# A change to a kernel

A Trainium2 kernel in raw Bass for eight cores. Each change is traced through the code before it is run; then its result is given, and at the end why.

## The inputs

From the reference program:

~~~python
kernel_name = 'mk_macaron_d1_jaxref_2048_02b817'
def setup_inputs(seed: int = 0):
    np.random.seed(seed)
    _w = jnp.asarray
    def _L0_attn_setup():
        import jax, jax.numpy as jnp
        import numpy as np
        HIDDEN = 2048
        NUM_HEADS = 16
        HEAD_DIM = 128
        WINDOW = 1024
        ROPE_THETA = 10000.0
        B, L = (1, 4096)
        def _apply_rotary(x, cos, sin):
            d2 = x.shape[-1] // 2
            x1, x2 = (x[..., :d2], x[..., d2:])
            return jnp.concatenate([x1 * cos - x2 * sin, x2 * cos + x1 * sin], axis=-1)
        key = jax.random.key(seed)
        k0, k1, k2, k3, k4 = jax.random.split(key, 5)
        s = 1.0 / np.sqrt(HIDDEN)
        return {'hidden_states': jax.random.normal(k0, (B, L, HIDDEN), dtype=jnp.float32), 'wq': jax.random.normal(k1, (HIDDEN, NUM_HEADS * HEAD_DIM), dtype=jnp.float32) * s, 'wk': jax.random.normal(k2, (HIDDEN, NUM_HEADS * HEAD_DIM), dtype=jnp.float32) * s, 'wv': jax.random.normal(k3, (HIDDEN, NUM_HEADS * HEAD_DIM), dtype=jnp.float32) * s, 'wo': jax.random.normal(k4, (NUM_HEADS * HEAD_DIM, HIDDEN), dtype=jnp.float32) * s}
    _L0_attn_in = _L0_attn_setup()
    def _L0_ffn_setup():
        import jax, jax.numpy as jnp
        import numpy as np
        TOP_K = 2
        SCALING = 32.0 / 16.0
        key = jax.random.key(seed)
        k1, k2, k3, k4 = jax.random.split(key, 4)
        B, S, D = (4, 2048, 2048)
        E, R = (8, 16)
        x = jax.random.normal(k1, (B, S, D), dtype=jnp.float32)
        gate_w = jax.random.normal(k2, (E, D), dtype=jnp.float32) * 0.02
        lora_A = jax.random.normal(k3, (E, R, D), dtype=jnp.float32) * 0.02
        lora_B = jax.random.normal(k4, (E, D, R), dtype=jnp.float32) * 0.02
        return {'x': x, 'gate_w': gate_w, 'lora_A': lora_A, 'lora_B': lora_B}
    _L0_ffn_in = _L0_ffn_setup()
    _d = {
        "L0_attn_hidden_states": _L0_attn_in["hidden_states"],
        "L0_attn_wq": _L0_attn_in["wq"],
        "L0_attn_wk": _L0_attn_in["wk"],
        "L0_attn_wv": _L0_attn_in["wv"],
        "L0_attn_wo": _L0_attn_in["wo"],
        "L0_ffn_gate_w": _L0_ffn_in["gate_w"],
        "L0_ffn_lora_A": _L0_ffn_in["lora_A"],
        "L0_ffn_lora_B": _L0_ffn_in["lora_B"],
    }
    _x0 = _d["L0_attn_hidden_states"]
    _d["L0_attn_hidden_states"] = jax.random.normal(jax.random.fold_in(jax.random.key(seed), 1), (4, 4096, 2048), dtype=_x0.dtype)
    del _x0
    return _d
~~~

## The kernel

This version passes the check below. Parts that the changes do not touch are left out, as marked.

~~~python
import numpy as np
import ml_dtypes
import concourse.bass as bass
import concourse.mybir as mybir
from concourse.bass_utils import run_bass_kernel_spmd
from concourse.bass import AP
from collections import namedtuple
from contextlib import ExitStack
F32 = mybir.dt.float32
BF16 = mybir.dt.bfloat16
U8 = mybir.dt.uint8
U32 = mybir.dt.uint32
# ... lines 13 to 15 left out
BSZ, SEQ, D = 4, 4096, 2048
# ... lines 17 to 42 left out
def _host_prepare(x, wq, wk, wv, wo, gate_w, lora_A, lora_B):
    r_, c_ = np.arange(128)[:, None], np.arange(128)[None, :]
    gA = np.ascontiguousarray(
        np.concatenate([np.asarray(gate_w).T.astype(np.float32, copy=False),
                        np.asarray(lora_A).reshape(ER, D).T.astype(np.float32, copy=False)],
                       axis=1).reshape(NCH, 128, GAW).transpose(1, 0, 2).reshape(128, NCH * GAW))
    bstack = np.ascontiguousarray(
        np.asarray(lora_B).transpose(0, 2, 1).reshape(ER, D).astype(np.float32, copy=False))
    shared = dict(wq=np.asarray(wq, np.float32), wk=np.asarray(wk, np.float32),
                  wv=np.asarray(wv, np.float32), wo=np.asarray(wo, np.float32),
                  gA=gA, bstack=bstack, ident=bf(np.eye(128)),
                  m_c=bf(np.where(c_ <= r_, 0.0, NEG)),
                  m_sel=(c_ > r_).astype(np.uint8),
                  m_wt=bf(r_ > c_), m_ct=bf(r_ <= c_))
    x = np.asarray(x, np.float32)
    in_maps = []
    for b in range(BSZ):
        for r in range(2):
            R = ROLES[r]
            t0 = FIRST[r] - R.OFF
            xe = np.zeros((MAXT, 128, D), np.float32)
            xe[0:R.NT] = x[b, t0 * 128:(t0 + R.NT) * 128].reshape(R.NT, 128, D)
            c2, s2 = _rope_tables(t0 * 128 + np.arange(MAXT * 128))
            in_maps.append(dict(shared, x_ext=xe, c2=c2, s2=s2,
                                role=np.array([[r]], np.uint32)))
    return in_maps
SEMS = (
    "ld_id", "ld_cst", "ld_tmp", "eps", "ld_tab", "ld_ga", "ld_bs", "ld_x0", "ld_x1", "ld_x2", "ld_x3", "ld_x4",
    "ld_s0", "ld_s1", "ld_s2", "ld_s3", "cast_w", "ld_wv3", "ld_wq0", "ld_wq1", "ld_wq2",
    "cast_qa", "cast_qd", "cast_o", "ld_wo0", "ld_wo1", "ld_wo2", "ld_wo3",
    "ld_un0", "ld_un1", "ld_u0", "ld_u1", "ld_c0", "ld_c1", "ld_qs0", "ld_qs1", "ld_os0", "ld_os1",
    "ld_k0", "ld_k1", "ld_k2", "ld_k3", "ld_v0", "ld_v1", "ld_v2", "ld_v3",
    "st_k0", "st_k1", "st_k2", "st_v0", "st_v1", "st_v2", "st_v3",
    "st_c", "st_un0", "st_un1", "st_un2", "st_un3", "st_un4",
    "st_q0", "st_q1", "st_o0", "st_o1", "st_y0", "st_y1",
    "x_mm", "x_ev", "t_xn", "t_un", "t_k0", "t_k1", "t_k2", "t_q0", "t_q1", "t_q2", "t_q3",
# ... lines 79 to 85 stand in the diff
)
Sems = namedtuple("Sems", SEMS)
class Kern:
    def __init__(self, nc, ctx):
        self.nc = nc
        dt = lambda n, s, d, k: nc.dram_tensor(n, s, d, kind=k).ap()
        self.roled = dt("role", [1, 1], U32, "ExternalInput")
        self.xd = dt("x_ext", [MAXT, 128, D], F32, "ExternalInput")
        self.wqd = dt("wq", [D, D], F32, "ExternalInput")
        self.wkd = dt("wk", [D, D], F32, "ExternalInput")
        self.wvd = dt("wv", [D, D], F32, "ExternalInput")
        self.wod = dt("wo", [D, D], F32, "ExternalInput")
        self.gAd = dt("gA", [128, NCH * GAW], F32, "ExternalInput")
        self.bsd = dt("bstack", [ER, D], F32, "ExternalInput")
        self.c2d = dt("c2", [128, MAXT * 64], F32, "ExternalInput")
        self.s2d = dt("s2", [128, MAXT * 64], F32, "ExternalInput")
        self.idd = dt("ident", [128, 128], BF16, "ExternalInput")
        self.mcd = dt("m_c", [128, 128], BF16, "ExternalInput")
        self.seld = dt("m_sel", [128, 128], U8, "ExternalInput")
        self.mwtd = dt("m_wt", [128, 128], BF16, "ExternalInput")
        self.mctd = dt("m_ct", [128, 128], BF16, "ExternalInput")
        self.yd = dt("y", [MAXQ, 128, D], F32, "ExternalOutput")
        self.kTd = dt("kT_s", [MAXT, 128, D], BF16, "Internal")
        self.vs = dt("v_s", [MAXT, 128, D], BF16, "Internal")
        self.cTd = dt("cT_s", [MAXQ, 128, ER], BF16, "Internal")
        self.unTs = dt("unT_s", [MAXQ, 128, D], BF16, "Internal")
# ... lines 112 to 123 left out
        self.s2_sb = tab[:, MAXT * 64:2 * MAXT * 64]
        self.cu = [tab[:, 2048 + 128 * j:2176 + 128 * j] for j in range(2)]
        self.uq = [tab[:, 1024 * j:1024 * j + 1024].bitcast(F32) for j in range(2)]
        self.gA_sb = sb("gA_sb", [128, NCH * GAW], BF16)
        self.bs_sb = sb("bs_sb", [128, D], BF16)
        self.w1 = sb("w1", [128, NCH * D], BF16)
        self.w2 = sb("w2", [128, NCH * D], BF16)
        self.xu = two("xu", [128, D], F32)
        wk = sb("work", [128, 24064], BF16)
        v = lambda a, n: wk[:, a:a + n]
        self.unT = [v(2048 * j, 2048) for j in range(G)]
        self.xn = [v(10240 + 2048 * j, 2048) for j in range(2)]
        self.xnT = v(14336, 2048)
        self.k_sb = [v(16384 + 512 * j, 512) for j in range(4)]
        self.rt_a = [v(18432 + 1024 * j, 512) for j in range(2)]
        self.rt_b = [v(18944 + 1024 * j, 512) for j in range(2)]
        self.v_sb = [v(20480 + 512 * j, 512) for j in range(4)]
        self.kT = [v(22528 + 512 * j, 512) for j in range(3)]
        self.xw = [self.w2[:, 4096 * j:4096 * j + 4096].bitcast(F32) for j in range(1, 4)]
        self.stage = [self.w2[:, 16384 + 4096 * j:20480 + 4096 * j].bitcast(F32) for j in range(4)]
        self.pT = [v(PTW * j, PTW) for j in range(PTB)]
        self.p = [v(20480, 1024), v(21504, 1024), v(6912, 1024)]
        self.p += [self.xu[1][:, 512 * j:512 * j + 512].bitcast(BF16) for j in range(2)]
        self.xk = [self.xu[0][:, 512 * j:512 * j + 512].bitcast(BF16) for j in range(2)]
        self.xv = [self.xu[0][:, 1024 + 512 * j:1536 + 512 * j].bitcast(BF16) for j in range(2)]
        self.wqs = [self.xu[0][:], self.xu[1][:], v(12288, 4096).bitcast(F32)]
# ... lines 150 to 155 stand in the diff
        self.q_sb = [v(16384 + 512 * j, 512) for j in range(4)]
        self.x3 = v(16384, 2048)
        self.x3T = v(18432, 2048)
        self.o_sb = [v(22528 + 512 * j, 512) for j in range(3)]
        self.eps = sb("eps_sb", [128, 1], F32)
        self.stat = two("stat", [128, 24], F32)
        self.mv = two("mv", [128, 2], F32)
        self.lnv = two("lnv", [128, 1], F32)
        self.warm = sb("warm", [128, 1], F32)
        self.rstd = two("rstd", [128, 1], F32)
        self.nmr = sb("nmr", [128, 1], F32)
        self.top = sb("top", [128, 8], F32)
        self.nt0 = sb("nt0", [128, 1], F32)
        self.gden = sb("gden", [128, 1], F32)
        self.grd = sb("grd", [128, 1], F32)
        self.p8 = sb("p8", [128, 8], F32)
        self.pm8 = sb("pm8", [128, 8], F32)
        self.g_sb = sb("g_sb", [128, GAW], F32)
        self.ch = sb("ch", [128, ER], BF16)
        self.chT = sb("chT", [128, 128], BF16)
        self.nm = sb("nm", [128, 4], F32)
        self.sums = sb("sums", [128, 16], F32)
        self.rcp = sb("rcp", [128, 16], F32)
        self.ps = ctx.enter_context(nc.psum_tensor("ps_all", [128, 4096], F32))
        self.S = Sems(*[ctx.enter_context(nc.semaphore(n)) for n in SEMS])
        S = self.S
# ... lines 182 to 195 left out
        self.st_y = (S.st_y0, S.st_y1)
# ... lines 197 to 205 left out
    def x(self, f):
        return self.xw[f - 2] if 2 <= f < G else self.xu[f % 2][:]
# ... lines 208 to 254 left out
    return [u[0:1], u[1:2], u[2:3], u[3:4]] if d >= 2 else [[], u[0:1], u[1:2], []]
def v_unit(R, t, qd):
    if t < G:
        return 4 * G + qd * G + t
    if t < R.NT - 4:
        return 8 * t + 4 + qd
    return 8 * (R.NT - 4) + 16 + 4 * qd + (t - (R.NT - 4))
def v_order(R, t, qd):
    if t < G:
        return qd * G + t
    if t < R.NT - 4:
        return 4 * t + qd
    return 4 * (R.NT - 4) + 4 * qd + (t - (R.NT - 4))
def kv_bank(r):
    return r % 3 if r < 4 * G else r % 6
def count(n, d, k):
    return len(range(d, n, k))
def tx(f):
    return 2 * f - 1 if f else 0
def tu(f):
    return 2 * f + 2 if f < G - 1 else 2 * G - 1
def ln1(f):
    return 2 * f if f else 1
def ln2(R, f):
    return 2 * f + 3 if f < R.NT - 1 else 2 * R.NT
def masked(R, a):
# ... lines 281 to 286 stand in the diff
    full = e >= 8
    kv = list(range(e - 7, e + 1)) if full else list(range(0, e + 1))
    return ph, e, kv, full
def last_use(R, m):
    ph, t = divmod(m, R.NT)
    return ph * R.NQ + min(t + 8, R.NT - 1) - R.OFF
def tp_slots(R):
    return range(8 * (R.NQ - 1), 8 * (R.NQ + 1) + 4)
def two_banks(R, n):
    return len(tile_of(R, n // 8)[2]) > 4
def tp_wide(R, k):
    return len([n for n in tp_slots(R)[:k] if two_banks(R, n)])
def p_slot(K, R, n):
    tp = tp_slots(R)
    if n < tp[0]:
        return K.p[n % 5], K.t_p[n % 5], n // 5
    if n in tp:
        return K.p[(n - tp[0]) % 3], None, None
    k = n - tp[-1] - 1
    return K.p[k % 3], K.t_r[k % 3], k // 3
def p_free(e, K, R, n):
    tp = tp_slots(R)
    _, sem, k = p_slot(K, R, n)
    if n in tp:
        j = n - tp[0]
        if j < 3:
# ... lines 313 to 336 left out
def pe_gate(e, K, F, bank, xnT):
    S = K.S
# ... lines 339 to 341 left out
    i.then_inc(S.g_mm, 1)
def pe_c(e, K, F, bank):
    S = K.S
# ... lines 345 to 351 left out
    S = K.S
# ... lines 353 to 360 left out
def pe_t(e, K, n, src, ln):
    S = K.S
    e.wait_ge(S.ln_ap, ln)
# ... lines 364 to 376 left out
    S = K.S
# ... lines 378 to 384 left out
    S = K.S
# ... lines 386 to 410 left out
    S = K.S
# ... lines 412 to 481 left out
    S = K.S
# ... lines 483 to 497 left out
def region(K, n):
    return K.ps[:, (n % 2) * 1024:(n % 2) * 1024 + 1024]
def pe_scores(e, K, R, a, h):
    S = K.S
# ... lines 502 to 522 left out
    if j >= 0 and h in (1, 2):
        e.wait_ge(S.x3_ev, 2 * j + h)
# ... lines 525 to 551 left out
    S = K.S
# ... lines 553 to 577 left out
    S = K.S
# ... lines 579 to 599 left out
    S = K.S
# ... lines 601 to 616 left out
            if h in (5, 7):
                pe_av(e, K, R, a, h // 2 - 2)
def pe_o(e, K, R, i, qd, c0, c1):
    S = K.S
    g, quad = 4 * i + qd, 2 * (R.NQ + i)
    if c0 == 0:
        e.wait_ge(K.ld_wo[qd], 64)
        if g < 2:
            p_evicted(e, K, R, len(tp_slots(R)))
        if g >= 2:
            e.wait_ge(S.o_add, g - 1)
        if g >= 9:
            e.wait_ge(S.y_add, 4 * R.NT + g - 8)
    if c0 == 0 and qd == 0:
        e.wait_ge(K.ld_os[i % 2], 16 * (i // 2 + 1))
        o_left(e, K, quad)
    for c in range(c0, c1):
        if c == 12 and qd == 0:
            o_left(e, K, quad + 1)
        m = e.matmul(K.bank(5 + g % 2), K.oT[i % 2][:, c * 128:(c + 1) * 128],
                     K.w(K.w1, qd, c), start=(c == 0), stop=False)
    if c1 == NCH:
        if qd == 0:
            e.wait_ge(K.ld_c[i % 2], 16 * (i // 2 + 1))
        e.matmul(K.bank(5 + g % 2), K.cu[i % 2], K.bs_sb[:, qd * 512:(qd + 1) * 512],
                 start=False, stop=True).then_inc(S.o_mm, 1)
# ... lines 643 to 648 stand in the diff
                     K.x3[:, (8 * x + c) * 128:(8 * x + c + 1) * 128], K.id_sb[:],
                     start=True, stop=True)
    m.then_inc(S.x3_mm, 1)
# ... lines 652 to 658 stand in the diff
                     K.gA_sb[:, c * GAW:(c + 1) * GAW], start=(c == 0), stop=(c == NCH - 1))
    i.then_inc(S.g_mm, 1)
def pe_c_b(e, K, R, j, n):
    S = K.S
    region_free(e, K, R, n)
    e.wait_ge(S.g_ch, R.NT + j + 1)
    e.matmul(region(K, n + 1)[:, 0:128], K.ch[:], K.id_sb[:],
             start=True, stop=True).then_inc(S.c_mm, 1)
def pe_y_b(e, K, R, j, s):
    S = K.S
    n = 4 * j + s
    if s == 0:
        e.wait_ge(S.c_ev, R.NT + j + 1)
    e.wait_ge(S.o_add, min(n + 8, 4 * R.NQ))
    if n >= 2:
        e.wait_ge(S.y_add, 4 * R.NT + n - 1)
    pe_y(e, K, s, 6 - s % 2)
def pe_phase_b2(e, K, R):
    S = K.S
    for i in range(R.NQ + 4):
        a = R.NQ + i
        att = i < R.NQ
        o2, o1 = 0 <= i - 2 < R.NQ, 0 <= i - 1 < R.NQ
        y4, f3 = 0 <= i - 4 < R.NQ, 0 <= i - 3 < R.NQ
        for h in range(8):
            n = 8 * a + h
            if att:
                pe_scores(e, K, R, a, h)
            pe_p(e, K, R, n - 2)
            c0, c1, c2 = (9, 11, 16) if h % 2 else (0, 2, 9)
            if h < 6 and o2:
                pe_o(e, K, R, i - 2, 1 + h // 2, c0, c1)
            if f3 and h < 2:
# ... lines 692 to 698 stand in the diff
            if h == 6 and o1:
                pe_o(e, K, R, i - 1, 0, 0, 4)
            if h == 6 and f3:
                pe_c_b(e, K, R, i - 3, n)
            if h == 6 and o1:
                pe_o(e, K, R, i - 1, 0, 4, 10)
            if h == 7 and o1:
# ... lines 706 to 711 stand in the diff
                pe_av(e, K, R, a, h // 2 - 2)
def dve_bn(e, K, L, xu, q):
    e.bn_stats(K.stat[L % 2][:, 6 * q:6 * q + 6],
               xu[:, q * 512:(q + 1) * 512]).then_inc(K.S.ln_st, 1)
def dve_aggr(e, K, L):
    S = K.S
    e.wait_ge(S.ln_st, 4 * L + 4)
    e.bn_aggr(K.mv[L % 2][:], K.stat[L % 2][:]).then_inc(S.ln_var, 1)
def dve_apply(e, K, L, xu, out):
    dve_aggr(e, K, L)
    e.wait_ge(K.S.ln_rstd, L + 1)
    e.tensor_scalar(out, xu, K.mv[L % 2][:, 0:1], K.rstd[L % 2][:, 0:1],
                    ALU.subtract, ALU.mult).then_inc(K.S.ln_ap, 1)
def dve_ln1(e, K, f):
    S = K.S
    K.x_landed(e, f)
    for q in range(4):
        dve_bn(e, K, ln1(f) - 1, K.x(f), q)
    if 1 <= f <= G:
        e.wait_ge(S.x_mm, 4 * tx(f - 1) + 4)
    elif f > G:
        e.wait_ge(S.t_xn, 16 * (f - G))
    dve_apply(e, K, ln1(f) - 1, K.x(f), K.xn[0])
def dve_ln2(e, K, R, f):
    S = K.S
    if 1 <= f <= G:
# ... lines 738 to 741 left out
def dve_top(e, K, own, lg):
    own.inc(e.max(K.top[:], lg))
    own.last(e)
    e.tensor_single_scalar(K.nt0[:], K.top[:, 0:1], -1.0, ALU.mult).then_inc(K.S.g_top, 1)
def dve_gates(e, K, own, F, lg, hh):
    S = K.S
    e.wait_ge(S.g_ex, F + 1)
    own.inc(e.scalar_tensor_tensor(K.pm8[:], lg, K.top[:, 1:2], K.p8[:], ALU.is_ge, ALU.mult,
                                   accum_out=K.gden[:, 0:1]))
    own.last(e)
    own.inc(e.reciprocal(K.grd[:], K.gden[:]))
    own.last(e)
    if F >= 1:
        e.wait_ge(S.c_mm, F)
    c8 = K.pm8[:]
    cbc = AP(c8.tensor, c8.offset, [list(c8.ap[0]), [1, 8], [0, 16]])
    e.scalar_tensor_tensor(K.ch[:].rearrange("p (x r) -> p x r", x=8),
                           hh.rearrange("p (x r) -> p x r", x=8), K.grd[:, 0:1], cbc,
                           ALU.mult, ALU.mult).then_inc(S.g_ch, 1)
def dve_gates_a(e, K, own, f):
    e.wait_ge(K.S.g_mm, f + 1)
    dve_top(e, K, own, K.bank(6, 0, 8))
    dve_gates(e, K, own, f, K.bank(6, 0, 8), K.bank(6, 8, GAW))
def dve_y(e, K, R, f, s):
    S = K.S
    e.wait_ge(S.y_mm, 4 * f + s + 1)
    x = K.x(f)[:, s * 512:(s + 1) * 512]
    e.tensor_add(x, x, K.bank(7 - s % 2)).then_inc(S.y_add, 1)
    e.wait_ge(S.y_add, 4 * f + s + 1)
    dve_bn(e, K, ln2(R, f) - 1, K.x(f), s)
def dve_y_out(e, K, R, j, s):
# ... lines 773 to 781 stand in the diff
    off = t * 64
    csl, ssl = K.c2_sb[:, off:off + 64], K.s2_sb[:, off:off + 64]
    cbc = AP(csl.tensor, csl.offset, [list(csl.ap[0]), [0, 4], [0, 2], [1, 64]])
    sbc = AP(ssl.tensor, ssl.offset, [list(ssl.ap[0]), [0, 4], [0, 2], [1, 64]])
    rot = AP(src.tensor, src.offset + 64, [list(src.ap[0]), [128, 4], [-64, 2], [1, 64]])
    x4 = lambda v: v.rearrange("p (h x j) -> p h x j", h=4, x=2)
    half = lambda v, x: AP(v.tensor, v.offset + 64 * x, [list(v.ap[0]), [128, 4], [1, 64]])
    ta, tb = K.rt_a[r % 2], K.rt_b[r % 2]
    e.tensor_tensor(x4(ta), x4(src), cbc, ALU.mult).then_inc(S.rope_t, 1)
    e.tensor_tensor(x4(tb), rot, sbc, ALU.mult).then_inc(S.rope_t, 1)
    e.wait_ge(S.rope_t, 3 * r + 2)
    e.tensor_tensor(half(src, 0), half(ta, 0), half(tb, 0), ALU.add).then_inc(S.rope_t, 1)
    e.tensor_tensor(half(src, 1), half(ta, 1), half(tb, 1), ALU.subtract).then_inc(S.rope, 1)
def dve_rope_k(e, K, R, t, qd):
    e.wait_ge(K.S.ld_tab, 32)
    e.wait_ge(K.S.kv_ev, k_unit(R, t, qd) + 1)
    r = k_order(t, qd)
    dve_rope(e, K, r, t, K.k_sb[r % 4])
def dve_front(e, K, R, own, f):
    dve_gates_a(e, K, own, f)
    dve_ln1(e, K, f + 1)
    for s in range(4):
        dve_y(e, K, R, f, s)
    dve_ln2(e, K, R, f)
WQBUF = (0, 1, 2, 0, 1, 2, 0, 1, 2, 0, 1, 0, 1, 0, 1, 0)
def wq_before(j):
    same = [i for i in range(j) if WQBUF[i] == WQBUF[j]]
    return same[-1] if same else None
def cast_wq(e, K, R, j):
    qd, g = divmod(j, 4)
# ... lines 812 to 869 left out
    S = K.S
# ... lines 871 to 882 left out
    S = K.S
# ... lines 884 to 887 left out
    S = K.S
# ... lines 889 to 907 left out
                dve_rcp(e, K, 2 * a - 1)
            if h == 7:
                dve_rcp(e, K, 2 * a)
def dve_o(e, K, R, i, qd):
    S = K.S
    g = 4 * i + qd
    if i < 2 and qd == 0:
        for sem in K.cast_q:
            e.wait_ge(sem, 8)
    if i == 1 and qd == 0:
        for j in (3, 4):
            e.wait_ge(K.t_p[j], 16 * count(tp_slots(R)[0], j, 5))
    if i >= 2:
        e.wait_ge(S.y_add, 4 * R.NT + g - 7)
    e.wait_ge(S.o_mm, g + 1)
    e.wait_ge(K.ld_u[g % 2], 16 * (g // 2 + 1))
    xu = K.xu[i % 2]
    e.tensor_add(xu[:, qd * 512:(qd + 1) * 512], K.uq[g % 2],
                 K.bank(5 + g % 2)).then_inc(S.o_add, 1)
    e.wait_ge(S.o_add, g + 1)
    dve_bn(e, K, 2 * R.NT + i, xu, qd)
def dve_ln3(e, K, R, j):
    S = K.S
    L = 2 * R.NT + j
    e.wait_ge(S.ln_st, 4 * L + 4)
    e.bn_aggr(K.mv[L % 2][:], K.stat[L % 2][:]).then_inc(S.ln_ag, 1)
# ... lines 934 to 939 stand in the diff
        a = R.NQ + i
        att = i < R.NQ
        o2 = 0 <= i - 2 < R.NQ
        y4, f3 = 0 <= i - 4 < R.NQ, 0 <= i - 3 < R.NQ
        for h in range(8):
            if att:
                dve_max(e, K, R, a, h)
            dve_p(e, K, R, 8 * a + h - 2)
            if h % 2 == 0 and o2:
                dve_o(e, K, R, i - 2, h // 2)
            if h == 6 and o2:
                dve_ln3(e, K, R, i - 2)
            if h == 3 and i <= R.NQ:
# ... lines 953 to 960 stand in the diff
            if h == 5 and f3:
# ... lines 962 to 967 stand in the diff
    e.activation(K.lnv[L % 2][:], K.mv[L % 2][:, 1:2], AF.Ln,
                 bias=K.eps[:, 0:1]).then_inc(S.ln_as, 1)
    e.wait_ge(S.ln_as, L + 1)
    e.activation(K.rstd[L % 2][:], K.lnv[L % 2][:, 0:1], AF.Exp,
                 scale=-0.5).then_inc(S.ln_rstd, 1)
def act_gex(e, K, F, lg):
    S = K.S
    e.wait_ge(S.g_top, F + 1)
    if F >= 1:
        e.wait_ge(S.g_ch, F)
    e.activation(K.p8[:], lg, AF.Exp, bias=K.nt0[:, 0:1]).then_inc(S.g_ex, 1)
def act_c(e, K, R, F, src):
    S = K.S
    e.wait_ge(S.c_mm, F + 1)
    if F >= 1:
        e.wait_ge(S.y_mm, 4 * F)
    if min(F, R.NT) > R.OFF:
        e.wait_ge(S.st_c, 16 * (min(F, R.NT) - R.OFF))
    e.activation(K.chT[:], src, AF.Copy).then_inc(S.c_ev, 1)
def act_k(e, K, R, t, qd):
    S = K.S
    r, o = k_unit(R, t, qd), k_order(t, qd)
    if o >= 4:
        e.wait_ge(K.t_k[(o - 4) % 3], 16 * ((o - 4) // 3 + 1))
    e.wait_ge(S.kv_mm, r + 1)
    e.activation(K.k_sb[o % 4], K.bank(kv_bank(r)), AF.Copy).then_inc(S.kv_ev, 1)
def act_v(e, K, R, t, qd):
    S = K.S
# ... lines 996 to 1004 left out
def load_piece(e, K, j):
    wd = K.wkd if j < 16 else K.wvd
    qd, g = divmod(j % 16, 4)
    e.dma_start(out=K.stage[stage_slot(j)].rearrange("p (c w) -> p c w", c=4),
                in_=wd[g * 512:(g + 1) * 512, qd * 512:(qd + 1) * 512].rearrange(
                    "(c p) w -> p c w", p=128)).then_inc(K.ld_s[stage_slot(j)], 16)
def act_cast(e, K, R, j0, j1):
    S = K.S
    for j in range(j0, j1):
        w = K.w1 if j < 16 else K.w2
        qd, g = divmod(j % 16, 4)
        e.wait_ge(K.ld_s[stage_slot(j)], 16 * stage_count(j))
        if 18 <= j < 24:
            e.wait_ge(S.ln_ap, ln2(R, 2 + (j - 18) // 2))
        e.activation(w[:, qd * 8192 + g * 2048:qd * 8192 + g * 2048 + 2048],
                     K.stage[stage_slot(j)], AF.Copy).then_inc(S.cast_w, 1)
        nxt = j + 4 if j < 20 else (j + 2 if 22 <= j < 26 else None)
        if nxt is not None:
            e.wait_ge(S.cast_w, j + 1)
            load_piece(e, K, nxt)
def act_t(e, K, n, out):
    S = K.S
    for q in range(4):
        e.wait_ge(S.x_mm, 4 * n + q + 1)
        e.activation(out[:, q * 512:(q + 1) * 512], K.bank(3 + (4 * n + q) % 3),
                     AF.Copy).then_inc(S.x_ev, 1)
def act_tx(e, K, f):
# ... lines 1032 to 1041 stand in the diff
    act_gex(e, K, 0, K.bank(6, 0, 8))
    act_c(e, K, R, 0, K.bank(6, 256, 384))
    act_tx(e, K, 1)
    act_cast(e, K, R, 0, 1)
    act_rstd(e, K, ln2(R, 0) - 1)
    act_gex(e, K, 1, K.bank(6, 0, 8))
    act_cast(e, K, R, 1, 2)
    for d in range(G):
        f, (u, v, w, z), j = d + 1, places(d), 4 * d + 2
        for t, qd in u:
            act_k(e, K, R, t, qd)
        if f < G:
            act_c(e, K, R, f, K.bank(6, 256, 384))
            act_rstd(e, K, ln1(f + 1) - 1)
        act_cast(e, K, R, j, j + 1)
        act_t(e, K, tu(d), K.unT[d])
        act_cast(e, K, R, j + 1, j + 2)
        for t, qd in v:
            act_k(e, K, R, t, qd)
        if f + 1 < G:
            act_tx(e, K, f + 1)
        act_cast(e, K, R, j + 2, j + 3)
        if f < G:
            act_rstd(e, K, ln2(R, f) - 1)
        for t, qd in w:
            act_k(e, K, R, t, qd)
# ... lines 1068 to 1115 left out
    S = K.S
# ... lines 1117 to 1124 left out
def act_exp(e, K, R, a, h):
    S = K.S
# ... lines 1127 to 1131 left out
    e.activation(p[:, 0:w], K.ps[:, (n % 2) * 1024:(n % 2) * 1024 + w], AF.Exp,
                 bias=K.nm[:, n % 4:n % 4 + 1],
# ... lines 1134 to 1138 left out
    S = K.S
# ... lines 1140 to 1146 left out
    S = K.S
# ... lines 1148 to 1160 left out
        e.wait_ge(K.st_v[d], 16 * R.NT)
    for k in range(4):
        act_q(e, K, R, 0, k)
    for a in range(R.NQ):
        q = a + 1 < R.NQ
        for h in range(8):
            act_p(e, K, R, 8 * a + h - 2)
            act_exp(e, K, R, a, h)
            if h % 2 == 1 and q:
                act_q(e, K, R, a + 1, h // 2)
            if h == 3 and a >= 1:
                act_av(e, K, R, 2 * a - 1)
            if h == 7:
                act_av(e, K, R, 2 * a)
def act_nm3(e, K, R, j):
    S = K.S
    L = 2 * R.NT + j
    act_rstd(e, K, L)
    e.wait_ge(S.ln_rstd, L + 1)
    if j >= 1:
        e.wait_ge(S.x3_ap, j)
    e.activation(K.nmr[:], K.mv[L % 2][:, 0:1], AF.Copy,
                 scale=K.rstd[L % 2][:, 0:1]).then_inc(S.ln_nm, 1)
def act_ln3(e, K, R, j):
    S = K.S
    L = 2 * R.NT + j
# ... lines 1187 to 1193 stand in the diff
    e.wait_ge(S.x3_mm, 2 * j + x + 1)
    if j >= 1:
        e.wait_ge(S.g_mm, R.NT + j)
    e.activation(K.x3T[:, x * 1024:(x + 1) * 1024], region(K, n + 1), AF.Copy).then_inc(S.x3_ev, 1)
def act_phase_b2(e, K, R):
    S = K.S
    for i in range(R.NQ + 3):
        a = R.NQ + i
        att = i < R.NQ
        o2 = 0 <= i - 2 < R.NQ
# ... lines 1204 to 1210 stand in the diff
                if i >= 4:
                    e.wait_ge(S.g_ch, R.NT + i - 3)
                e.activation(K.g_sb[:], region(K, n + 1)[:, 0:GAW], AF.Copy).then_inc(S.g_cp, 1)
            if h == 6 and f3:
                act_c(e, K, R, R.NT + i - 3, region(K, n + 1)[:, 0:128])
            act_p(e, K, R, n - 2)
            if att:
                act_exp(e, K, R, a, h)
            if h == 3 and i <= R.NQ:
                act_av(e, K, R, 2 * a - 1)
            if h == 4 and f3:
                act_gex(e, K, R.NT + i - 3, K.g_sb[:, 0:8])
            if h == 6 and o2:
                act_nm3(e, K, R, i - 2)
                act_ln3(e, K, R, i - 2)
            if h == 7 and att:
                act_av(e, K, R, 2 * a)
def cast_piece(e, K, j):
    qd, g = divmod(j, 4)
    e.dma_start(out=K.wob[qd][:, g * 4:(g + 1) * 4, :],
                in_=K.wod[g * 512:(g + 1) * 512, qd * 512:(qd + 1) * 512].rearrange(
                    "(c p) w -> p c w", p=128)).then_inc(K.S.cast_o, 16)
def load_wv3(e, K, g):
    o = 3 * 8192 + g * 2048
    e.dma_start(out=K.w2[:, o:o + 2048].rearrange("p (c w) -> p c w", c=4),
                in_=K.wvd[g * 512:(g + 1) * 512, 1536:2048].rearrange("(c p) w -> p c w", p=128)
                ).then_inc(K.S.ld_wv3, 16)
def load_wo(e, K, R, n):
    j, x = divmod(n, 4)
    if n == 0:
        e.wait_ge(K.S.cast_o, 256)
    if x == 0:
        e.wait_ge(K.S.q_mm, 4 * (R.NQ - 1) + j + 1)
    o = j * 8192 + x * 2048
    e.dma_start(out=K.w1[:, o:o + 2048].rearrange("p (c w) -> p c w", c=4),
                in_=K.wob[j][:, x * 4:(x + 1) * 4, :]).then_inc(K.ld_wo[j], 16)
def pool_st_k(e, K, t, qd):
    o = k_order(t, qd)
    e.wait_ge(K.t_k[o % 3], 16 * (o // 3 + 1))
    e.dma_start(out=K.kTd[t][:, qd * 512:(qd + 1) * 512], in_=K.kT[o % 3]).then_inc(K.st_k[o % 3], 16)
def pool_st_v(e, K, R, t, qd):
    o = v_order(R, t, qd)
    e.wait_ge(K.S.kv_ev, v_unit(R, t, qd) + 1)
    e.dma_start(out=K.vs[t][:, qd * 512:(qd + 1) * 512], in_=K.v_sb[o % 4]).then_inc(K.st_v[o % 4], 16)
def pool_st_c(e, K, R, f):
    if f >= R.OFF:
        e.wait_ge(K.S.c_ev, f + 1)
        e.dma_start(out=K.cTd[f - R.OFF], in_=K.chT[:]).then_inc(K.S.st_c, 16)
def pool_st_un(e, K, R, f):
    if f >= R.OFF:
        if f < G:
            e.wait_ge(K.S.x_ev, 4 * tu(f) + 4)
# ... lines 1263 to 1273 stand in the diff
    e.dma_start(out=K.s2_sb, in_=K.s2d[:]).then_inc(S.ld_tab, 16)
    for d in range(G):
        u = stage_units(d)
        if d + 1 < G:
            pool_st_c(e, K, R, d + 1)
        pool_st_un(e, K, R, d)
        for t, qd in u:
            pool_st_k(e, K, t, qd)
    for d in range(G, G + 3):
        for t, qd in stage_units(d):
            pool_st_k(e, K, t, qd)
    e.wait_ge(S.cast_w, 28)
    for g in range(4):
        load_wv3(e, K, g)
    for qd in range(4):
        f = G + qd // 2
        for t in range(G):
            if qd % 2 == 0 and t == 2:
                pool_st_c(e, K, R, f)
            pool_st_v(e, K, R, t, qd)
            if qd % 2 == 1 and t == 2:
                pool_st_un(e, K, R, f)
    j = 0
    for t in range(G, R.NT):
        f = t + 2
        pool_st_k(e, K, t, 0)
# ... lines 1300 to 1331 left out
def pool_k_load(e, K, R, m):
    S = K.S
    ph, t = divmod(m, R.NT)
# ... lines 1335 to 1346 left out
def pool_v_load(e, K, R, m):
    S = K.S
    ph, t = divmod(m, R.NT)
# ... lines 1350 to 1364 left out
def pool_mask(e, K, R, n):
    S = K.S
    a, h = divmod(n, 8)
    ph, et, kv, full = tile_of(R, a)
    p_landed(e, K, R, n)
    if full:
        pT = K.pT[n % PTB]
        e.tensor_tensor(pT[:, 1024:1152], pT[:, 896:1024], K.mwt_sb[:], ALU.mult).then_inc(S.pm, 1)
        e.tensor_tensor(pT[:, 896:1024], pT[:, 896:1024], K.mct_sb[:], ALU.mult).then_inc(S.pm, 1)
# ... lines 1374 to 1377 left out
def pool_st_o(e, K, quad):
    o_left(e, K, quad)
    i, j = divmod(quad, 2)
    e.dma_start(out=K.oTd[i][:, j * 512:(j + 1) * 512], in_=K.o1T[j]).then_inc(K.st_o[j], 16)
def pool_qT(e, K, R, i):
    S = K.S
# ... lines 1384 to 1404 left out
    S = K.S
# ... lines 1406 to 1412 left out
    S = K.S
    e.wait_ge(S.ld_cst, 64)
    plan = ring_loads(R)
    for a in range(R.NQ):
        for h in range(8):
            if 8 * a + h >= 2:
                pool_mask(e, K, R, 8 * a + h - 2)
            if h == 0 and a >= 2:
                pool_st_o(e, K, 2 * a - 3)
            if h == 1 and a == R.NQ - 1:
                pool_qT(e, K, R, 0)
            if h == 2:
                for m in plan[a]:
                    pool_k_load(e, K, R, m)
                pool_st_q(e, K, a, 2)
            if h == 4:
                for m in plan[a]:
                    pool_v_load(e, K, R, m)
                pool_st_q(e, K, a, 3)
            if h == 5 and a >= 1:
                pool_st_o(e, K, 2 * a - 2)
            if a == R.NQ - 2 and h == 7:
                pool_tmp(e, K, R)
            if a == R.NQ - 2 and h in (3, 5, 7):
                load_wo(e, K, R, h // 2 - 1)
            if a == R.NQ - 1 and h < 6:
                load_wo(e, K, R, 3 + h)
# ... lines 1440 to 1446 stand in the diff
        e.wait_ge(S.o_mm, 4 * (i - 1))
    if i == 0:
        e.wait_ge(S.q_mm, 4 * R.NQ)
    e.wait_ge(S.st_o0, 16 * (i + 1))
    e.wait_ge(S.st_o1, 16 * (i + 1))
    e.dma_start(out=K.oT[i % 2][:, 0:1024], in_=K.oTd[i]).then_inc(K.ld_os[i % 2], 16)
def pool_phase_b2(e, K, R):
    S = K.S
    plan = ring_loads(R)
    for i in range(R.NQ + 4):
        a = R.NQ + i
        att = i < R.NQ
        for h in range(8):
            if 8 * a + h - 2 < 16 * R.NQ:
                pool_mask(e, K, R, 8 * a + h - 2)
            if h == 0 and i == 0:
                pool_st_o(e, K, 2 * R.NQ - 3)
            if h == 0 and i == 1:
                pool_st_o(e, K, 2 * R.NQ - 1)
            if h == 1 and i + 1 < R.NQ:
                pool_qT(e, K, R, i + 1)
            if h == 2 and att:
                for m in plan[a]:
                    pool_k_load(e, K, R, m)
            if h == 4 and att:
                for m in plan[a]:
                    pool_v_load(e, K, R, m)
            if h == 5 and i == 0:
                pool_st_o(e, K, 2 * R.NQ - 2)
            if i == 0 and h < 6:
                load_wo(e, K, R, 9 + h)
            if i == 1 and h == 0:
                load_wo(e, K, R, 15)
            if h == 1 and i == 1:
# ... lines 1481 to 1490 stand in the diff
    e.dma_start_transpose(out=out.rearrange("p (c q) -> p c q", c=nb), in_=in_).then_inc(sem, 16)
def sp_k(e, K, t, qd):
    o = k_order(t, qd)
    e.wait_ge(K.S.rope, o + 1)
    if o >= 3:
        e.wait_ge(K.st_k[o % 3], 16 * (o // 3))
    sp_t(e, K.kT[o % 3], K.k_sb[o % 4], 4, K.t_k[o % 3])
def sp_xn(e, K, f):
    S = K.S
    e.wait_ge(S.ln_ap, ln1(f))
    if f >= 1:
        e.wait_ge(S.g_mm, f)
    sp_t(e, K.xnT, K.xn[0], NCH, S.t_xn)
def sp_x(e, K, R, f):
    if f < 2:
        e.wait_ge(K.S.ln_ap, ln2(R, f))
        e.dma_start(out=K.xu[f][:], in_=K.xd[6 - f]).then_inc(K.ld_x[f], 16)
    elif f + 2 < R.NT:
        e.wait_ge(K.S.ln_ap, ln2(R, f))
        e.dma_start(out=K.x(f), in_=K.xd[f + 2]).then_inc(K.ld_x[f % 2], 16)
def sp_xw(e, K, f):
    e.dma_start(out=K.x(f), in_=K.xd[f]).then_inc(K.ld_xw[f - 2], 16)
def sp_un(e, K, R, f):
    S = K.S
    sp_x(e, K, R, f)
    e.wait_ge(S.ln_ap, ln2(R, f))
    e.wait_ge(S.kv_mm, v_unit(R, f - G, 3) + 1)
# ... lines 1518 to 1528 stand in the diff
    for j in range(1, 4):
        load_piece(e, K, j)
    e.wait_ge(S.ld_s3, 16)
    sp_xw(e, K, 3)
    for dst, src in ((K.mc_sb, K.mcd), (K.sel_sb, K.seld),
                     (K.mwt_sb, K.mwtd), (K.mct_sb, K.mctd)):
        e.dma_start(out=dst[:], in_=src[:]).then_inc(S.ld_cst, 16)
    e.wait_ge(S.cast_w, 4)
    sp_xw(e, K, 4)
    for d in range(G):
        if d == 4:
            sp_xn(e, K, G)
        for t, qd in stage_units(d):
            sp_k(e, K, t, qd)
        if d == 0:
            sp_x(e, K, R, 1)
        if d == 2:
            sp_x(e, K, R, 0)
    for d in range(G, G + 3):
        for t, qd in stage_units(d):
            sp_k(e, K, t, qd)
    for f in (G, G + 1):
        sp_xn(e, K, f + 1)
        sp_un(e, K, R, f)
    for t in range(G, R.NT):
        f = t + 2
        if f + 1 < R.NT:
            sp_xn(e, K, f + 1)
        for qd in range(4):
            sp_k(e, K, t, qd)
        if f < R.NT:
            sp_un(e, K, R, f)
        if f == R.NT - 1:
            sp_wq(e, K, R, 0)
            sp_wq(e, K, R, 1)
def sp_wq(e, K, R, j):
    S = K.S
# ... lines 1566 to 1568 left out
    elif b < 2:
        e.wait_ge(S.ln_ap, 2 * R.NT)
    else:
        e.wait_ge(S.t_xn, 16 * (R.NT - G))
        e.wait_ge(S.t_un, 16 * (R.NT - G))
        e.wait_ge(S.g_mm, R.NT)
    qd, g = divmod(j, 4)
# ... lines 1576 to 1579 left out
    S = K.S
# ... lines 1581 to 1589 left out
    S = K.S
# ... lines 1591 to 1600 left out
    S = K.S
# ... lines 1602 to 1611 left out
    S = K.S
# ... lines 1613 to 1617 left out
    S = K.S
# ... lines 1619 to 1627 left out
    S = K.S
# ... lines 1629 to 1649 left out
    S = K.S
# ... lines 1651 to 1658 left out
    S = K.S
# ... lines 1660 to 1666 left out
    S = K.S
# ... lines 1668 to 1690 left out
        program(ROLES[0])
    with e.Else():
        program(ROLES[1])
def build():
    nc = bass.Bass("TRN2", target_bir_lowering=False)
    with ExitStack() as ctx:
        K = Kern(nc, ctx)
        blk = ctx.enter_context(nc.Block())
        @blk.tensor
        def _(e):
            def program(R):
                pe_phase_a(e, K, R)
                pe_phase_b1(e, K, R)
                pe_phase_b2(e, K, R)
            each_role(e, K, program)
        @blk.vector
        def _(e):
            def program(R):
                own = Count(K.S.g_dv)
                dve_phase_a(e, K, R, own)
                dve_phase_b1(e, K, R)
                dve_phase_b2(e, K, R, own)
            each_role(e, K, program)
        @blk.scalar
        def _(e):
            def program(R):
# ... lines 1717 to 1722 stand in the diff
            def program(R):
# ... lines 1724 to 1729 stand in the diff
            def program(R):
# ... lines 1731 to 1736 stand in the diff
           L0_attn_wo, L0_ffn_gate_w, L0_ffn_lora_A, L0_ffn_lora_B):
    x = np.asarray(L0_attn_hidden_states, np.float32)
    in_maps = _host_prepare(x, L0_attn_wq, L0_attn_wk, L0_attn_wv, L0_attn_wo,
                            L0_ffn_gate_w, L0_ffn_lora_A, L0_ffn_lora_B)
    nc = build()
    res = run_bass_kernel_spmd(nc, in_maps, core_ids=list(range(8)))
    out = np.empty((BSZ, SEQ, D), np.float32)
    for c in range(8):
        b, row0, n = own_rows(c)
        y = np.asarray(res.results[c]["y"], np.float32).reshape(MAXQ * 128, D)
        out[b, row0:row0 + n, :] = y[0:n]
    return out
~~~

## The check

Each version is built for the chip and then run in the instruction-level simulator with its race detector on. The run must end, and the outputs must be finite and agree with the reference within bounds. A version can fail by a data race, a semaphore race, a deadlock, NaN or inf, wrong values, a read of memory that it has not written, or a refusal by the build. The simulator fills memory that was never written with NaN and refuses most reads of bytes that still belong to an earlier tile.

## Change 1, to the kernel above

~~~diff
--- before.py
+++ after.py
@@ -79,7 +79,7 @@
     "t_p0", "t_p1", "t_p2", "t_p3", "t_p4", "t_r0", "t_r1", "t_r2",
     "o_t0", "o_t1", "o_t2",
     "p_mm5", "p_mm6", "p_ev5", "p_ev6",
-    "ln_st", "ln_ag", "ln_var", "ln_as", "ln_rstd", "ln_nm", "ln_ap", "x3_ap", "x3_mm", "x3_ev",
+    "ln_st", "ln_ag", "ln_var", "ln_as", "ln_rstd", "ln_nm", "ln_ap", "x3_ap", "x3_mm", "x3_ev", "x3_apd", "x3_evd",
     "g_mm", "g_cp", "g_dv", "g_top", "g_ex", "g_pm", "g_ch", "c_mm", "c_ev", "y_mm", "y_add",
     "kv_mm", "kv_ev", "rope_t", "rope", "q_mm", "q_ev", "o_mm", "o_add",
     "s_mm", "a_sel", "a_max", "a_exp", "pm", "a_rcp", "av_mm", "av_ev", "av_t",
@@ -150,6 +150,8 @@
         self.q2T = [v(7936 + 512 * j, 512) for j in range(2)]
         self.o1T = [v(8960 + 512 * j, 512) for j in range(2)]
         self.ys = [v(7936 + 1024 * j, 1024).bitcast(F32) for j in range(2)]
+        self.yl = self.ys + [v(20480 + 1024 * j, 1024).bitcast(F32) for j in range(2)]
+        self.yl += [v(1024 * j, 1024).bitcast(F32) for j in range(4)]
         self.unTB = [v(10240 + 2048 * j, 2048) for j in range(2)]
         self.oT = self.unTB
         self.qT = [v(14336 + 1024 * j, 1024) for j in range(2)]
@@ -281,6 +283,13 @@
     b1 = max(0, min(a, R.NQ) - max(0, 8 - R.OFF))
     b2 = max(0, a - R.NQ - max(0, 8 - R.OFF))
     return 8 * (b1 + b2)
+def y_place(K, R, n):
+    j, s = divmod(n, 4)
+    if j < R.NQ - 2:
+        return K.ys[s % 2], n // 2
+    if j == R.NQ - 2:
+        return K.yl[s], n // 2 if s < 2 else 0
+    return K.yl[4 + s], 0
 def tile_of(R, a):
     ph, i = divmod(a, R.NQ)
     e = i + R.OFF
@@ -643,6 +652,8 @@
 def pe_x3(e, K, R, j, x, n):
     S = K.S
     e.wait_ge(S.x3_ap, j + 1)
+    if j == R.NQ - 1 and x == 1:
+        e.wait_ge(S.x3_apd, 1)
     region_free(e, K, R, n)
     for c in range(8):
         m = e.matmul(region(K, n + 1)[:, c * 128:(c + 1) * 128],
@@ -652,7 +663,11 @@
 def pe_gate_b(e, K, R, j, n):
     S = K.S
     region_free(e, K, R, n)
-    e.wait_ge(S.x3_ev, 2 * j + 2)
+    if j < R.NQ - 1:
+        e.wait_ge(S.x3_ev, 2 * j + 2)
+    else:
+        e.wait_ge(S.x3_ev, 2 * j + 1)
+        e.wait_ge(S.x3_evd, 1)
     out = region(K, n + 1)[:, 0:GAW]
     for c in range(NCH):
         i = e.matmul(out, K.x3T[:, c * 128:(c + 1) * 128],
@@ -692,7 +707,7 @@
                 pe_x3(e, K, R, i - 3, h, n)
             if f3 and h == 2:
                 pe_gate_b(e, K, R, i - 3, n)
-            if y4 and h in (1, 3, 5):
+            if y4 and h in (1, 3, 5) and i != R.NQ + 2:
                 pe_y_b(e, K, R, i - 4, h // 2 + 1)
             if h < 6 and o2:
                 pe_o(e, K, R, i - 2, 1 + h // 2, c1, c2)
@@ -706,6 +721,9 @@
                 pe_o(e, K, R, i - 1, 0, 10, 16)
             if h == 7 and f3:
                 pe_y_b(e, K, R, i - 3, 0)
+            if h == 7 and i == R.NQ + 1:
+                for s in range(1, 4):
+                    pe_y_b(e, K, R, R.NQ - 2, s)
             if h in (1, 3) and i <= R.NQ:
                 pe_av(e, K, R, a - 1, h // 2 + 2)
             if h in (5, 7) and att:
@@ -773,9 +791,10 @@
     S = K.S
     F, n = R.NT + j, 4 * j + s
     e.wait_ge(S.y_mm, 4 * F + s + 1)
-    if n >= 2:
-        e.wait_ge(K.st_y[n % 2], 16 * (n // 2))
-    e.tensor_add(K.ys[n % 2], K.xu[j % 2][:, s * 512:(s + 1) * 512],
+    out, before = y_place(K, R, n)
+    if before:
+        e.wait_ge(K.st_y[n % 2], 16 * before)
+    e.tensor_add(out, K.xu[j % 2][:, s * 512:(s + 1) * 512],
                  K.bank(6 - s % 2)).then_inc(S.y_add, 1)
 def dve_rope(e, K, r, t, src):
     S = K.S
@@ -934,6 +953,20 @@
     e.wait_ge(S.ln_ag, j + 1)
     e.tensor_single_scalar(K.mv[L % 2][:, 0:1], K.mv[L % 2][:, 0:1], -1.0,
                            ALU.mult).then_inc(S.ln_var, 1)
+def dve_ln3_last(e, K, R):
+    S = K.S
+    j = R.NQ - 1
+    L = 2 * R.NT + j
+    e.wait_ge(S.ln_nm, j + 1)
+    e.wait_ge(S.x3_mm, 2 * j)
+    e.tensor_scalar(K.x3[:, 1024:2048], K.xu[j % 2][:, 1024:2048], K.rstd[L % 2][:, 0:1],
+                    K.nmr[:, 0:1], ALU.mult, ALU.add).then_inc(S.x3_apd, 1)
+def dve_x3_last(e, K, R, n):
+    S = K.S
+    j = R.NQ - 1
+    e.wait_ge(S.x3_mm, 2 * j + 2)
+    e.wait_ge(S.g_mm, R.NT + j)
+    e.tensor_copy(K.x3T[:, 1024:2048], region(K, n + 1)).then_inc(S.x3_evd, 1)
 def dve_phase_b2(e, K, R, own):
     S = K.S
     for i in range(R.NQ + 4):
@@ -953,8 +986,10 @@
                 dve_rcp(e, K, 2 * a - 1)
             if h == 7 and att:
                 dve_rcp(e, K, 2 * a)
-            if h in (1, 3, 5) and y4:
+            if h in (1, 3, 5) and y4 and i != R.NQ + 2:
                 dve_y_out(e, K, R, i - 4, h // 2 + 1)
+            if h == 1 and i == R.NQ + 2:
+                dve_x3_last(e, K, R, 8 * a + h)
             if h == 3 and f3:
                 e.wait_ge(S.g_cp, i - 2)
                 dve_top(e, K, own, K.g_sb[:, 0:8])
@@ -962,6 +997,10 @@
                 dve_gates(e, K, own, R.NT + i - 3, K.g_sb[:, 0:8], K.g_sb[:, 8:GAW])
             if h == 7 and f3:
                 dve_y_out(e, K, R, i - 3, 0)
+            if h == 7 and i == R.NQ + 1:
+                dve_ln3_last(e, K, R)
+                for s in range(1, 4):
+                    dve_y_out(e, K, R, R.NQ - 2, s)
 def act_rstd(e, K, L):
     S = K.S
     e.wait_ge(S.ln_var, L + 1)
@@ -1032,10 +1071,11 @@
     if f >= 1:
         e.wait_ge(K.S.g_mm, f)
     act_t(e, K, tx(f), K.xnT)
+def act_first(e, K):
+    e.wait_ge(K.S.eps, 1)
+    e.activation(K.warm[:], K.eps[:], AF.Exp)
 def act_phase_a(e, K, R):
     S = K.S
-    e.wait_ge(S.eps, 1)
-    e.activation(K.warm[:], K.eps[:], AF.Exp)
     act_rstd(e, K, 0)
     act_tx(e, K, 0)
     act_rstd(e, K, 1)
@@ -1187,7 +1227,8 @@
     e.wait_ge(S.ln_nm, j + 1)
     if j >= 1:
         e.wait_ge(S.x3_mm, 2 * j)
-    e.activation(K.x3, K.xu[j % 2][:], AF.Identity, bias=K.nmr[:, 0:1],
+    w = D if j < R.NQ - 1 else 1024
+    e.activation(K.x3[:, 0:w], K.xu[j % 2][:, 0:w], AF.Identity, bias=K.nmr[:, 0:1],
                  scale=K.rstd[L % 2][:, 0:1]).then_inc(S.x3_ap, 1)
 def act_x3(e, K, R, j, x, n):
     S = K.S
@@ -1204,7 +1245,7 @@
         f3 = 0 <= i - 3 < R.NQ
         for h in range(8):
             n = 8 * a + h
-            if h < 2 and f3:
+            if f3 and (h == 0 or h == 1 and i - 3 < R.NQ - 1):
                 act_x3(e, K, R, i - 3, h, n)
             if h == 2 and f3:
                 e.wait_ge(S.g_mm, R.NT + i - 2)
@@ -1263,11 +1304,13 @@
         else:
             e.wait_ge(K.S.t_un, 16 * (f - G + 1))
         e.dma_start(out=K.unTs[f - R.OFF], in_=K.unT[f % G]).then_inc(K.st_un[f % G], 16)
-def pool_phase_a(e, K, R):
+def pool_first(e, K):
     S = K.S
     e.memset(K.eps[:], 1e-5).then_inc(S.eps, 1)
     e.dma_start(out=K.gA_sb[:], in_=K.gAd[:]).then_inc(S.ld_ga, 16)
     e.dma_start(out=K.bs_sb[:], in_=K.bsd[:]).then_inc(S.ld_bs, 16)
+def pool_phase_a(e, K, R):
+    S = K.S
     pool_st_c(e, K, R, 0)
     e.wait_ge(S.c_ev, 1)
     e.dma_start(out=K.c2_sb, in_=K.c2d[:]).then_inc(S.ld_tab, 16)
@@ -1440,7 +1483,7 @@
 def pool_st_y(e, K, R, i, s):
     n = 4 * i + s
     e.wait_ge(K.S.y_add, 4 * (R.NT + i) + s + 1)
-    e.dma_start(out=K.yd[i][:, s * 512:(s + 1) * 512], in_=K.ys[n % 2]).then_inc(K.st_y[n % 2], 16)
+    e.dma_start(out=K.yd[i][:, s * 512:(s + 1) * 512], in_=y_place(K, R, n)[0]).then_inc(K.st_y[n % 2], 16)
 def pool_oT(e, K, R, i):
     S = K.S
     if i >= 2:
@@ -1481,10 +1524,11 @@
                 pool_oT(e, K, R, 0)
             if h == 7 and 1 <= i < R.NQ:
                 pool_oT(e, K, R, i)
-            if h == 0 and 0 <= i - 4 < R.NQ:
-                pool_st_y(e, K, R, i - 4, 0)
-            if h in (2, 4, 6) and 0 <= i - 4 < R.NQ:
+            if h % 2 == 0 and 0 <= i - 4 < R.NQ and i != R.NQ + 2:
                 pool_st_y(e, K, R, i - 4, h // 2)
+            if h == 7 and i == R.NQ + 1:
+                for s in range(4):
+                    pool_st_y(e, K, R, R.NQ - 2, s)
     for s in range(2):
         e.wait_ge(K.st_y[s], 32 * R.NQ)
 def sp_t(e, out, in_, nb, sem):
@@ -1518,11 +1562,13 @@
     if f - G >= R.OFF:
         e.wait_ge(K.st_un[f % G], 16 * len([j for j in range(R.OFF, f) if j % G == f % G]))
     sp_t(e, K.unT[f % G], K.xn[1], NCH, S.t_un)
-def sp_phase_a(e, K, R):
+def sp_first(e, K):
     S = K.S
     e.dma_start(out=K.xu[0][:], in_=K.xd[0]).then_inc(S.ld_x0, 16)
     e.dma_start(out=K.id_sb[:], in_=K.idd[:]).then_inc(S.ld_id, 16)
     e.dma_start(out=K.xu[1][:], in_=K.xd[1]).then_inc(S.ld_x1, 16)
+def sp_phase_a(e, K, R):
+    S = K.S
     e.wait_ge(S.ld_x0, 16)
     load_piece(e, K, 0)
     sp_xw(e, K, 2)
@@ -1717,6 +1763,7 @@
                 act_phase_a(e, K, R)
                 act_phase_b1(e, K, R)
                 act_phase_b2(e, K, R)
+            act_first(e, K)
             each_role(e, K, program)
         @blk.gpsimd
         def _(e):
@@ -1724,6 +1771,7 @@
                 pool_phase_a(e, K, R)
                 pool_phase_b1(e, K, R)
                 pool_phase_b2(e, K, R)
+            pool_first(e, K)
             each_role(e, K, program)
         @blk.sync
         def _(e):
@@ -1731,6 +1779,7 @@
                 sp_phase_a(e, K, R)
                 sp_phase_b1(e, K, R)
                 sp_phase_b2(e, K, R)
+            sp_first(e, K)
             each_role(e, K, program)
     return nc
 def kernel(L0_attn_hidden_states, L0_attn_wq, L0_attn_wk, L0_attn_wv,
~~~

### Trace

1. The hunks, in order:
   - Semaphores `x3_apd` and `x3_evd` are added.
   - `yl` holds eight y slots: the two `ys`, `v(20480)` and `v(21504)`, and `v(0)`, `v(1024)`, `v(2048)`, `v(3072)`.
   - `y_place` picks the slot and the `st_y` count.
   - `pe_x3` and `pe_gate_b` wait on the new semaphores for j=NQ-1.
   - PE y columns 1..3 of block NQ-2 move from i=NQ+2 to i=NQ+1, h=7.
   - `dve_y_out` uses `y_place`. `dve_ln3_last` writes the upper half of `x3`, and `dve_x3_last` the upper half of `x3T`.
   - The DVE loop gets the same y move.
   - The ACT and Pool openings are split off as `act_first` and `pool_first`.
   - `act_ln3` narrows to 1024 columns for the last block, and `act_x3` skips its last x=1.
   - `pool_st_y` and the Pool loop follow the y move.
   - `sp_first` is split off, and all three `*_first` are called before `each_role`.

2. y order on PE. `y_mm` and `y_add` are counted by n=4j+s, so is n still issued in sequence?
   - At i=NQ+1, h=1,3,5 issue block NQ-3, s=1..3. h=7 issues block NQ-2, s=0, then s=1..3.
   - At i=NQ+2, `i != R.NQ + 2` drops the old calls, and h=7 issues block NQ-1, s=0. At i=NQ+3, h=1,3,5 issue s=1..3.
   - The DVE calls come out in the same sequence, each n once.

3. Operands of the earlier y matmuls. Is bank 5 or 6 still in use by `pe_o`?
   - `e.wait_ge(S.o_add, min(n + 8, 4 * R.NQ))` gives 4NQ for n=4(NQ-2)+s. The last `dve_o` is at i=NQ+1, h=6, ahead of DVE's h=7.
   - Bank reuse within y: n waits for `y_add` 4NT+n-1, that is for y n-2, which used the same bank `6 - s%2`. Closed.
   - chT: s=0 waits `c_ev` NT+j+1. The next overwrite is `act_c` with F=NT+NQ-1, which waits `y_mm` 4F; the four moved matmuls are within that count.

4. Cycle check at i=NQ+1, h=6 and 7.
   - DVE runs `dve_y_out(NQ-2,0)`, then `dve_ln3_last`, which waits `ln_nm` NQ.
   - That comes from `act_nm3` at ACT's h=6. Before it ACT runs `act_c` for block NQ-2: `c_mm` from PE's h=6, and `y_mm` 4(NT+NQ-2), finished by PE at h=5.
   - `act_nm3` needs `ln_var` from `dve_ln3` at DVE's h=6. PE's y s=2 needs DVE's y s=0, issued before `dve_ln3_last`; s=3 needs y s=1, issued after it.
   - Nothing in this chain depends on a later PE instruction. The other wait, `x3_mm` 2(NQ-1), is met by PE at i=NQ+1, h=0 and 1. No cycle.

5. `dve_ln3_last` memory.
   - It writes x3[1024:2048]; ACT now writes only 0:1024 for j=NQ-1, so the halves are disjoint.
   - Readers of block NQ-2's x3 are done by `x3_mm` 2j.
   - The pages warn that consecutive DVE instructions do not order a read after a write. Here xu goes through `o_add`, `ln_st`, `ln_ag`, `ln_var`, then ACT's `ln_rstd` and `ln_nm`, so the chain runs on semaphores. `nmr` and `rstd` are covered by the same `ln_nm` wait.
   - The formula is x*rstd+nmr, with the mean already negated by `-1.0`. It equals ACT's scale and bias.
   - Two fp32 `[P,1]` scalars share a dtype, as the Trainium skill's VectorE page requires.

6. `pe_x3` for the last block: x=0 reads columns 0..1023 after `x3_ap` NQ. x=1 reads 1024..2047 after `x3_apd` 1. Each half has its producer's wait.

7. `dve_x3_last` at i=NQ+2, h=1.
   - With n=8a+1, `region(K, n + 1)` is region 0, banks 0 and 1. PE passes the same n for x=1, and `x3_mm` 2NQ covers it.
   - ACT may read x=0 from region 1 (banks 2 and 3) at the same time. That is a different bank, so no collision by the Trainium skill's PSUM page.
   - The old x3T upper half was read by gate NQ-2: `g_mm` NT+NQ-1 covers it.
   - A VectorE copy from fp32 PSUM to bf16 SBUF is a legal read and write.

8. `pe_gate_b` count.
   - For j=NQ-1, blocks before it give 2(NQ-1) increments of `x3_ev`, and x=0 adds one, so 2j+1 is reached. `x3_evd` gives the other half.
   - It writes region 1 (h=2, n even), whose last reader is ACT's x=0, included in 2j+1.
   - `pe_scores` waits on `x3_ev` only for attention, i<NQ; the index j is set in left-out lines. If it is i-3, it stays at or below NQ-4. Other printed waits, such as `x3_ap` j in `act_nm3`, end at NQ-1.

9. New y slots: do they overlap live data?
   - `yl[2]` and `yl[3]` are p[0] and p[1], elements 20480..22527. x3T ends at 20480 and o_sb starts at 22528.
   - The last attention slot is n=16NQ-1, consumed by `pe_av` at i=NQ, h=3. Its p is read by a transpose into pT, which PE must have before that matmul; the exact wait lines are left out.
   - The moved write waits on `y_mm` of a PE matmul later in PE order. The Trainium skill's TensorE page states that matmuls complete in program order, so the earlier `pe_av` is finished too.
   - `yl[4..7]` cover elements 0..4095, the low pT area (p[2] begins at 6912). Those are written at i=NQ+2, h=7 and later, behind the same `pe_av`. qT, unTB, x3 and o1T all start above 7936.

10. `st_y` counts.
    - For j<NQ-2 the count n//2 is as before, and zero means no wait (n=0,1).
    - Block NQ-2, s=0: 16·2(NQ-2) is exactly the earlier stores of even n. No later even store has been issued, because Pool waits for this `y_add`. s=1 is alike on `st_y1`.
    - s=2 and s=3, and block NQ-1, use fresh slots written once, with no wait to make.
    - Several stores can then be in flight on one semaphore. The two-DMAs-in-flight warning concerns partial counts; the only later wait is `32 * R.NQ`, the total of 2NQ stores of 16 on each, so only full completion meets it.

11. Pool. At i=NQ+1, h=0,2,4,6 store block NQ-3; h=7 stores block NQ-2; i=NQ+2 none; i=NQ+3 block NQ-1. Each source is `y_place(...)[0]`, matching DVE's, after its `y_add`.

12. Hoisted openings. `pool_first` sets eps and `act_first` waits for it. `sp_first` issues xu[0], ident, xu[1] ahead of `e.wait_ge(S.ld_x0, 16)`, still in `sp_phase_a`. Every removed line reappears once. The head of `each_role` is left out; the printed operands touch no register. `S` is rebound in each remaining function.

13. Builder limits. The printed semaphore names number under the 256 on the core, of which some are reserved, and `yl` allocates nothing, being views of `work`.

14. Weighing: no fault was met in the printed lines. The riskiest new access is the store of y into the p and pT bytes; the `y_mm` wait in `dve_y_out`, behind `pe_av` in PE order, closes it. Remaining doubt lies with left-out lines such as `region_free` and `each_role`. The forecast is a pass.

Verdict before the run: it passes the check (chance of passing: 85 in 100).

### Result

The version passed the check. It also gave the right result on a Trainium2 chip.

## Why change 1 passed

A near version failed with a semaphore race:

~~~text
SemaphoreRace: DVE (I-26555) waits for semaphore $163 st_y0 >= 528, which can be met by Pool (I-37713) (incremented it to 528) and also by Pool (I-37717) (incremented it to 544): on hardware the wait may pass after either.
~~~

From that version to this one:

~~~diff
--- before.py
+++ after.py
@@ -152,4 +152,5 @@
         self.ys = [v(7936 + 1024 * j, 1024).bitcast(F32) for j in range(2)]
         self.yl = self.ys + [v(20480 + 1024 * j, 1024).bitcast(F32) for j in range(2)]
+        self.yl += [v(1024 * j, 1024).bitcast(F32) for j in range(4)]
         self.unTB = [v(10240 + 2048 * j, 2048) for j in range(2)]
         self.oT = self.unTB
@@ -289,5 +290,5 @@
     if j == R.NQ - 2:
         return K.yl[s], n // 2 if s < 2 else 0
-    return K.yl[s], n // 2 - 1
+    return K.yl[4 + s], 0
 def tile_of(R, a):
     ph, i = divmod(a, R.NQ)
~~~

The easiest place to break was reuse of y slots at the tail. Pool now issues all four stores of block NQ-2 together at i=NQ+1, h=7, and s=2 and s=3 take slots of their own with no wait on `st_y`, so two DMAs can be in flight on each `st_y` semaphore. A wait for the earlier one alone is then ambiguous.

The near version did that: its last block used `return K.yl[s], n // 2 - 1`. For s=0 that is 16·(2NQ-3), although 2NQ-2 stores on `st_y0` may already be issued. The message's 528 = 16·33 gives NQ=18 if this is the wait. The two Pool increments, to 528 and 544, are then likely the stores of s=0 and s=2 of block NQ-2.

The rule is in the message and in the Trainium skill's DMA page: with two DMAs in flight on one semaphore, an intermediate count does not show that the earlier one has landed.

The passing version uses `return K.yl[4 + s], 0`, with four more slots from `v(1024 * j, 1024)`. The last block waits on no earlier store. Every remaining DVE wait counts all stores issued on its semaphore, since Pool's next store needs the `y_add` after that wait. The final `32 * R.NQ` is the full total: 2NQ stores of 16.

The trace in hindsight. The forecast was right, and step 10 decided it: it counted the `st_y` stores, saw that several can be in flight on one semaphore, and found that only the full total is waited for later. Step 3 miscounts in passing: only three of block NQ-2's four y matmuls moved, since s=0 was already at i=NQ+1, h=7; its wait on `y_mm` 4F covers all four, so its conclusion stands. Step 9 rested partly on left-out transpose waits, step 8 on an assumed index in `pe_scores`, and step 12 on the unseen head of `each_role`. The pass settles in the simulator that these raised nothing, and the chip run gave the right result.

To carry over. When a change issues several DMAs on one semaphore at once, check that each later wait on it asks for the count of all stores issued so far, save any whose increments are ordered after the increments it counts, or that the later writes use fresh slots whose earlier readers are finished.
